# A change to a kernel

A Trainium2 kernel in raw Bass. Each change is traced through the code before it is run; then its result is given, and at the end why.

## The kernel

This version passes the check below. Parts that the changes do not touch are left out, as marked.

~~~python
from contextlib import ExitStack
import concourse.bass as bass
from concourse import mybir
ALU = mybir.AluOpType
ACT = mybir.ActivationFunctionType
AX_X = mybir.AxisListType.X
F32 = mybir.dt.float32
F32R = mybir.dt.float32r
BF16 = mybir.dt.bfloat16
I32 = mybir.dt.int32
P = 128
C_IDENT = 0
# ... lines 13 to 15 left out
C_TILE = 145
# ... lines 17 to 22 left out
class Uses:
    def __init__(self, filled, drained, total, **first):
        self.filled, self.drained, self.total, self.first = filled, drained, total, first
    def before(self, i, use, n=0):
        return i * self.total + (self.first[use] + n + 1)
    def after(self, i, use, n=0):
        return i * self.total + (self.first[use] + n + 2)
    def full(self, i, use, n=0):
        return i * self.total + (self.first[use] + n + 1)
def conv_attn_moe_kernel(nc, x, cst, tri, tokid, pad_ids, wqk, bqk, wvT, bvB, gammaB, wq, bq, lunch, wvD, bvD, wp, bpB,
                         routerT, w13, w2T, out):
    IMAGES, C, N = x.shape
    TILES = N // P
    TOKENS = IMAGES * N
    DQK = 16
    STACK = 4 * DQK
    HEADS = wp.shape[1]
    EXPERTS = routerT.shape[1]
    HID2 = w13.shape[2]
    HID = HID2 // 2
    CHUNK = -(-HID // 3)
    REGION = TOKENS
    FFN_TILES = 2 * TOKENS // P + EXPERTS
# ... lines 46 to 50 left out
    assert GROUPS % 2 == 1
    AHEAD = 6
    H13 = 170
    W_A = HID2 // 2 + 1
# ... lines 55 to 60 stand in the diff
    with ExitStack() as ctx:
        def sb(name, shape, dt=F32):
            return ctx.enter_context(nc.sbuf_tensor(name + "_sb", shape, dt))
        def psum(name, shape):
            return ctx.enter_context(nc.psum_tensor(name, shape, F32))
        def sem(name):
            return ctx.enter_context(nc.semaphore(name))
# ... lines 68 to 70 left out
        wvT_s = sb("wvT_s", [P, C])
        vec_s = sb("vec_s", [P, 2])
        bvB_s = sb("bvB_s", [P, C])
        wq_s = sb("wq_s", [P, HEADS * P])
# ... lines 75 to 88 stand in the diff
        qk_sum = sb("qk_sum", [P, N])
        qk_hi = sb("qk_hi", [P, N], F32R)
        q_stack = sb("q_stack", [STACK + 2, N], F32R)
        k_stack = sb("k_stack", [STACK + 2, N], F32R)
        gbv = sb("gbv", [P, C])
        v_ext = sb("v_ext", [P, TILES, VCOLS])
        xt = sb("xt", [P, TILES, C])
# ... lines 96 to 101 left out
        t1 = sb("t1", [P, TILES, C])
        stats = sb("stats", [P, TILES, 6])
        mean_var = sb("mean_var", [P, TILES, 2])
        var_eps = sb("var_eps", [P, TILES])
        minus_half = sb("minus_half", [P, TILES])
        rstd = sb("rstd", [P, TILES])
        ln1 = sb("ln1", [P, TILES, C])
# ... lines 109 to 123 stand in the diff
        ln2 = sb("ln2", [P, TILES, C])
        small = sb("small", [P, 8, TILES])
        logit = sb("logit", [P, TILES, EXPERTS])
        prob = sb("prob", [P, TILES, EXPERTS])
# ... lines 128 to 132 left out
        both = sb("both", [P, TILES, EXPERTS], BF16)
# ... lines 134 to 176 left out
        y_out = [place_of[:, 4 * h:4 * h + 4, :].rearrange("p n c -> p (n c)") for place_of in (t1, ln1, ln2, xt) for h in range(2)]
        bank_a = [psum(f"bank_a{h}", [P, 512]) for h in range(2)]
        bank_s = [psum(f"bank_s{h}", [P, N]) for h in range(2)]
        bank_c = [psum(f"bank_c{h}", [P, 512]) for h in range(2)]
        loaded = {n: sem(f"{n}_loaded") for n in ("cst", "wqk", "wv", "attn", "router", "w2", "tok")}
        x_loaded, w13_loaded, w13_parts = sem("x_loaded"), sem("w13_loaded"), sem("w13_parts")
# ... lines 183 to 209 stand in the diff
        ids_ready, placed = sem("ids_ready"), sem("placed")
        slot_ready = sem("slot_ready")
        gathered = [sem(f"gathered{k}") for k in range(SLOTS8)]
        scattered = [sem(f"scattered{k}") for k in range(SLOTS8)]
        x_turned, x_hi_ready, x_lo_ready = sem("x_turned"), sem("x_hi_ready"), sem("x_lo_ready")
        h13_ready, silu_ready, hidden_ready = sem("h13_ready"), sem("silu_ready"), sem("hidden_ready")
# ... lines 216 to 222 stand in the diff
                for j in range(groups * SLOTS8):
                    tile(first + j, j % SLOTS8, j)
            begin(0, 1)
            body(0, 1)
            for g in range((GROUPS - 3) // 2):
                begin(g * 2 + 1, 2)
# ... lines 229 to 237 stand in the diff
        def gathered_value(t, k):
            return (t - k) * (16 // SLOTS8) + 16
        scattered_value = gathered_value
        ident = cst_s[:, C_IDENT:C_IDENT + P]
        block = ctx.enter_context(nc.Block())
        @block.sync
        def _(sp):
            sp.dma_start(xc[:], x[0]).then_inc(x_loaded, 16)
            sp.dma_start(wqk_s[:], wqk).then_inc(loaded["wqk"], 16)
            sp.dma_start(vec_s[:, 0:1], bqk).then_inc(loaded["wqk"], 16)
            sp.dma_start(vec_s[:, 1:2], gammaB).then_inc(loaded["wqk"], 16)
            sp.dma_start(cst_s[:], cst).then_inc(loaded["cst"], 16)
            sp.dma_start(tri_s[:], tri).then_inc(loaded["cst"], 16)
            sp.dma_start(wvT_s[:], wvT).then_inc(loaded["wv"], 16)
            sp.dma_start(bvB_s[:], bvB).then_inc(loaded["wv"], 16)
            for dst, src in ((wq_s, wq), (bq_s, bq), (lunch_s, lunch), (wvD_s, wvD), (bvD_s, bvD), (wp_raw, wp), (bpB_s, bpB)):
                sp.dma_start(dst if dst is wp_raw else dst[:], src).then_inc(loaded["attn"], 16)
# ... lines 255 to 279 left out
            for h in range(HALVES):
                for k in range(2):
                    rows = y_dram[k * TOKENS + h * HALF:k * TOKENS + (h + 1) * HALF, :]
# ... lines 283 to 288 left out
        def _(pe):
            def mm(bank, lhsT, rhs, start=True, stop=True):
                return nc.tensor.matmul(bank, lhsT, rhs, start=start, stop=stop)
# ... lines 292 to 324 left out
            def scores_by_key(i, m):
# ... lines 326 to 333 left out
                last.then_inc(s.filled, 1)
            def weigh_values(i, n):
                if n == 0:
                    for s in S:
                        pe.wait_ge(s.drained, s.after(i, "scores", TILES // 2 - 1))
                c = Cb[n % 2]
                pe.wait_ge(c.drained, c.before(i, "pv", n // 2))
# ... lines 341 to 343 left out
                last.then_inc(c.filled, 1)
            def turn_half(bank, src, h):
                for j in range(4):
                    last = nc.tensor.transpose(bank[:, j * C:(j + 1) * C], src[:, 4 * h + j, :], ident)
                return last
            def turn_ln1(i, h):
# ... lines 350 to 386 stand in the diff
                turn_half(bank_a[h], ln2, h).then_inc(A[h].filled, 1)
            def route(i, h):
                if h == 0:
                    pe.wait_ge(A[0].drained, A[0].before(*routed(A[0], i, "route")))
                pe.wait_ge(A[h].drained, A[h].after(*routed(A[h], i, "ln2")))
                for n in range(4 * h, 4 * h + 4):
                    last = mm(bank_a[0][:, n * EXPERTS:(n + 1) * EXPERTS], lnT[:, n * P:(n + 1) * P], routerT_s[:])
                if h == 1:
                    last.then_inc(A[0].filled, 1)
            def rank(i):
                pe.wait_ge(gate_step, i * GATE_STEPS + BOTH_STEP)
                pe.wait_ge(S[0].drained, S[0].before(*routed(S[0], i, "rank")))
                W = TILES * EXPERTS
                flat = both[:].rearrange("p n e -> p (n e)")
                mm(bank_s[0][:, 0:W], tri_s[:, 0:P], flat, stop=False)
                for n in range(1, TILES):
                    mm(bank_s[0][:, n * EXPERTS:W], tri_s[:, P:2 * P], flat[:, 0:W - n * EXPERTS], start=False, stop=False)
                for n in range(TILES):
# ... lines 405 to 412 stand in the diff
                for n in range(TILES):
# ... lines 414 to 419 stand in the diff
                    if not first and n == 4:
                        for h in range(2):
                            route(i - 1, h)
# ... lines 423 to 454 stand in the diff
            project_xt(0)
            pe.wait_ge(loaded["wv"], 32)
            project_v(0)
# ... lines 458 to 467 stand in the diff
            image(IMAGES - 1, last=True)
            for h in range(2):
                turn_ln2(IMAGES - 1, h)
                route(IMAGES - 1, h)
            rank(IMAGES - 1)
            def turn_x(t, k):
                at_least(pe, x_lo_ready, t - 1)
                pe.wait_ge(gathered[k], gathered_value(t, k))
                nc.tensor.transpose(bank_a[k % 2][:, 0:P], x_rows[k], ident).then_inc(x_turned, 1)
            def hidden13(t, k, e):
# ... lines 478 to 480 left out
                for h, cols in enumerate((slice(0, W_A), slice(W_A, HID2))):
                    dst = bank_s[k % 2][:, H13 + cols.start:H13 + cols.stop]
# ... lines 483 to 491 left out
            def result(t, k, e):
                pe.wait_ge(hiddenT_ready, t + 1)
                at_least(pe, y_kept, t)
                for c in range(3):
                    rows = min(CHUNK, HID - c * CHUNK)
# ... lines 497 to 540 left out
        def _(act):
            def stack_sums(i):
                for h in range(2):
                    act.wait_ge(A[h].filled, A[h].full(i, "qk"))
                    act.wait_ge(stack_step, i * STACK_STEPS + 1)
                    nc.scalar.activation(qk_sum[:, h * HALF:(h + 1) * HALF], bank_a[h][:, :], ACT.Identity,
                                         bias=vec_s[:, 0:1]).then_inc(A[h].drained, 1)
            def keep_xt(i):
                for h in range(2):
                    if not isinstance(i, int) or i > 0:
                        act.wait_ge(Cb[h].drained, Cb[h].after(i - 1, "pv", K - 1))
                    act.wait_ge(A[h].filled, A[h].full(i, "xt"))
                    nc.scalar.copy(xt[:, 4 * h:4 * h + 4, :], bank_a[h][:, :].rearrange("p (n c) -> p n c", c=C)).then_inc(A[h].drained, 1)
            def max_rows(i):
                for h in range(2):
                    act.wait_ge(A[h].filled, A[h].full(i, "rows"))
                    nc.scalar.copy(q_stack[STACK:STACK + 2, h * HALF:(h + 1) * HALF],
                                   bank_a[h][STACK:STACK + 2, :]).then_inc(A[h].drained, 1)
            def exps(i, m):
                s = S[m % 2]
                act.wait_ge(s.filled, s.full(i, "scores", m // 2))
                nc.scalar.activation(probs[:, m, :], bank_s[m % 2][:, :], ACT.Exp, scale=DQK ** -0.5).then_inc(s.drained, 1)
            def split_w13(part):
                act.wait_ge(w13_loaded, 16)
# ... lines 565 to 580 stand in the diff
            def gate_exps(i):
                act.wait_ge(gate_step, i * GATE_STEPS + SECOND_STEP)
                nc.scalar.activation(prob[:].rearrange("p n e -> p (n e)"), logit[:].rearrange("p n e -> p (n e)"), ACT.Exp)
                nc.scalar.activation(second[:], lesser[:], ACT.Exp).then_inc(exp_ready, 1)
            def image(i, first=False, last=False):
                if not first:
                    for h in range(2):
                        keep_ln2T(i - 1, h)
                    gate_exps(i - 1)
                if not last:
# ... lines 591 to 603 stand in the diff
            image(0, first=True)
            for i in range(1, IMAGES - 1):
                image(i)
            image(IMAGES - 1, last=True)
            keep_ln2T(IMAGES - 1, 0)
            split_w13(slice(0, 4 * HID2))
# ... lines 610 to 612 left out
            def silu(t, k):
                act.wait_ge(h13_ready, t + 1)
                at_least(act, hidden_ready, t - 1)
                nc.scalar.activation(silu1[k % 2], bank_s[k % 2][:, H13:H13 + HID], ACT.Silu).then_inc(silu_ready, 1)
# ... lines 617 to 642 left out
        def _(dve):
            V = nc.vector
            def step(ins, s, start, n):
                ins.then_inc(s, 1)
                dve.wait_ge(s, start + n)
            def bcast_e(ap):
                return ap.unsqueeze(2).broadcast_to([P, TILES, EXPERTS])
            def make_stacks(i):
                s0 = i * STACK_STEPS + 1
# ... lines 652 to 654 left out
                for k, (dst, lo) in enumerate(((q_stack, 0), (k_stack, STACK))):
                    rows = slice(lo, lo + STACK)
# ... lines 657 to 664 left out
            def row_max(i, n):
                for h in range(2):
                    dve.wait_ge(A[h].filled, A[h].full(i, "scores", n))
                    V.reduce_max(row_max2[:, n, h:h + 1], bank_a[h][:, :], AX_X).then_inc(A[h].drained, 1)
            def negate_max(i):
                s0 = i * MAX_STEPS
                for h in range(2):
                    dve.wait_ge(A[h].drained, A[h].after(i, "scores", TILES - 1))
                step(V.tensor_reduce(neg_max[:], row_max2[:], AX_X, ALU.max, negate=True), max_step, s0, 1)
                step(V.tensor_copy(neg_max_hi[:], neg_max[:]), max_step, s0, 2)
                V.tensor_copy(max_cols[:, :, STACK], neg_max_hi[:].bitcast(F32)).then_inc(max_step, 1)
                V.tensor_tensor(max_cols[:, :, STACK + 1], neg_max[:], neg_max_hi[:].bitcast(F32), ALU.subtract).then_inc(max_step, 1)
            def attended(i, n):
                c = Cb[n % 2]
                dve.wait_ge(c.filled, c.full(i, "pv", n // 2))
                s0 = (i * TILES) + n
                V.reciprocal(rden[:, n:n + 1], bank_c[n % 2][:, C:VCOLS]).then_inc(den_ready, 1)
                dve.wait_ge(den_ready, s0 + 1)
# ... lines 683 to 689 stand in the diff
                V.tensor_scalar(var_eps[:, tiles], mean_var[:, tiles, 1], eps, None, ALU.add).then_inc(norm_step, 1)
            def normalise(i, src, dst, tiles, which):
                dve.wait_ge(rstd_ready, i * 4 + (which + 1))
                for n in range(tiles.start, tiles.stop):
                    last = V.tensor_scalar(dst[:, n, :], src(n), mean_var[:, n, 0:1], rstd[:, n:n + 1], ALU.subtract, ALU.mult)
                last.then_inc(norm_step, 1)
            def t1_stats(i, n):
                c = Cb[n % 2]
                dve.wait_ge(c.drained, c.after(i, "pv", n // 2))
                last = V.bn_stats(stats[:, n, :], t1[:, n, :])
# ... lines 700 to 740 stand in the diff
            def gate_chain(i, from_step):
                done = [from_step]
                def at(ins):
                    done[0] += 1
                    step(ins, gate_step, i * GATE_STEPS, done[0])
                return at
            def shift_logits(i):
                at = gate_chain(i, 0)
                psl = bank_a[0][:, 0:TILES * EXPERTS].rearrange("p (n e) -> p n e", e=EXPERTS)
                dve.wait_ge(A[0].filled, A[0].full(*routed(A[0], i, "route")))
                at(V.tensor_reduce(mx, psl, AX_X, ALU.max))
                V.tensor_tensor(logit[:], psl, bcast_e(mx), ALU.subtract).then_inc(A[0].drained, 1)
                dve.wait_ge(A[0].drained, A[0].after(*routed(A[0], i, "route")))
# ... lines 754 to 779 left out
            def keep_ranks(i):
                at = gate_chain(i, BOTH_STEP)
                W = TILES * EXPERTS
                dve.wait_ge(exp_ready, i + 1)
                dve.wait_ge(S[0].filled, S[0].full(*routed(S[0], i, "rank")))
                at(V.tensor_tensor(logit[:], bank_s[0][:, 0:W].rearrange("p (n e) -> p n e", e=EXPERTS),
                                   base[:].unsqueeze(1).broadcast_to([P, TILES, EXPERTS]), ALU.add))
                V.tensor_tensor(base[:], bank_s[0][:, W:W + EXPERTS], base[:], ALU.add).then_inc(S[0].drained, 1)
            def set_slots(i):
# ... lines 789 to 791 left out
                at(V.tensor_reduce(slot_f, pick[:].rearrange("p k n e -> p (k n) e"), AX_X, ALU.add))
                dve.wait_ge(tok_step, i + 1)
                at(V.tensor_copy(slots[:], slot_f))
            def image(i, first=False, last=False):
                half_a, half_b, t1_tile = slice(0, 4), slice(4, 8), lambda n: t1[:, n, :]
                for n in range(TILES):
# ... lines 798 to 803 stand in the diff
                        norm_vars(i, half_a, 0, 1e-5)
                    if n == 5:
                        if not first:
                            shift_logits(i - 1)
                        normalise(i, t1_tile, ln1, half_a, 0)
                    if n == 6 and not first:
                        pick_first(i - 1)
                t1_stats(i, TILES - 1)
                norm_vars(i, half_b, 4, 1e-5)
# ... lines 813 to 837 stand in the diff
            for bank in (*A, *S, *Cb):
                dve.sem_inc(bank.drained, 1)
            for s, by in ((stack_step, 1), (tok_step, 1), (ln2_stored, 16)):
                dve.sem_inc(s, by)
            dve.wait_ge(loaded["wqk"], 48)
            dve.wait_ge(loaded["cst"], 32)
            dve.wait_ge(loaded["wv"], 32)
            V.tensor_scalar(gbv[:], bvB_s[:], vec_s[:, 1:2], None, ALU.mult).then_inc(consts_made, 1)
# ... lines 846 to 851 left out
            dve.wait_ge(loaded["attn"], 16 * 7)
            V.tensor_scalar(nbq[:], bq_s[:], float(N), None, ALU.mult).then_inc(heads_made, 1)
            V.tensor_reduce(lunch_sum[:], lunch_s[:], AX_X, ALU.add).then_inc(setup, 1)
            V.tensor_copy(base[:], cst_s[:, C_BASE:C_BASE + EXPERTS]).then_inc(setup, 1)
            dve.wait_ge(setup, 2)
            V.tensor_scalar(lunch_sum[:], lunch_sum[:], float(max(P, lunch.shape[1])) ** -0.5, None, ALU.mult).then_inc(heads_made, 1)
            V.tensor_reduce(wp_sum[:], wp_raw.rearrange("p k c -> p c k"), AX_X, ALU.add).then_inc(heads_made, 1)
# ... lines 859 to 868 stand in the diff
            pick_first(IMAGES - 1)
            pick_second(IMAGES - 1)
            def ready_token(t, k):
                V.tensor_scalar(tok_slot[:, k:k + 1], ids[:, bass.ds(t, 1)], TOKENS - 1, None, ALU.bitwise_and).then_inc(slot_ready, 1)
# ... lines 873 to 882 left out
            dve.wait_ge(S[0].filled, S[0].full(*routed(S[0], IMAGES - 1, "rank")))
# ... lines 884 to 893 left out
            expert, before, row = (tile_at[:, k:k + 1] for k in range(3))
# ... lines 895 to 934 left out
            tiles = cst_s[0:1, C_TILE:C_TILE + FFN_TILES]
# ... lines 936 to 975 left out
            def add_first(h):
# ... lines 977 to 981 left out
                last.then_inc(y_added, 1)
            def keep_out(h):
                dve.wait_ge(y_turned, h + 1)
                V.tensor_copy(y_out[h], bank_a[h % 2][:, :]).then_inc(out_kept, 1)
# ... lines 986 to 990 left out
        @block.gpsimd
        def _(pool):
            G = nc.gpsimd
# ... lines 994 to 1008 stand in the diff
            pool.wait_ge(loaded["attn"], 16 * 7)
            pool.wait_ge(loaded["tok"], 16)
# ... lines 1011 to 1022 stand in the diff
                    rstds(i, which)
            image(0, first=True)
            for i in range(1, IMAGES):
                image(i)
            for k, part in enumerate((slice(0, 4 * HID2), slice(4 * HID2, W13))):
                pool.wait_ge(w13_parts, k + 1)
                G.tensor_tensor(w13_lo[:, part], w13_raw[:, part], w13_hi[:, part].bitcast(F32), ALU.subtract).then_inc(w13_low, 1)
# ... lines 1030 to 1039 stand in the diff
                    gather(t + AHEAD, (k + AHEAD) % SLOTS8)
                scatter(t, k)
            pool.wait_ge(ids_stored, 16 * 2 * TILES * (IMAGES - 1))
            pool.wait_ge(ln2_stored, 16 * IMAGES + 16)
            pool.wait_ge(rows_ready, 1)
            G.indirect_dma_start(ids_rows[:], None, ids_dram.rearrange("(a b) c -> a (b c)", b=P),
                                 bass.IndirectOffsetOnAxis(ap=tile_row[0:FFN_TILES, :], axis=0)).then_inc(ids_loaded, 16)
# ... lines 1047 to 1050 left out
def host_layout(np, ml, d):
# ... lines 1052 to 1054 left out
    tiles = n // P
# ... lines 1056 to 1060 left out
    ident = np.eye(P, dtype=np.float32)
# ... lines 1062 to 1072 left out
    rows = np.arange(P)
# ... lines 1074 to 1114 left out
~~~

## The check

Each version is built for the chip and then run in the instruction-level simulator with its race detector on. The run must end, and the outputs must be finite and agree with the reference within bounds. A version can fail by a data race, a semaphore race, a deadlock, NaN or inf, wrong values, a read of memory that it has not written, or a refusal by the build. The simulator fills memory that was never written with NaN and refuses most reads of bytes that still belong to an earlier tile.

## Change 1, to the kernel above

~~~diff
--- before.py
+++ after.py
@@ -55,6 +55,8 @@
     SLOTS = pad_ids.shape[0] * pad_ids.shape[1]
     HALF = N // 2
     VCOLS = C + 1
+    RING = 4
+    PAIRS = HEADS // 2
     ids_dram = nc.dram_tensor("ids_dram", [SLOTS, 1], I32, kind="Internal").ap()
     ln2_dram = nc.dram_tensor("ln2_dram", [TOKENS, C], F32, kind="Internal").ap()
     y_dram = nc.dram_tensor("y_dram", [RESULTS, C], F32, kind="Internal").ap()
@@ -75,14 +77,16 @@
         bq_s = sb("bq_s", [P, HEADS])
         lunch_s = sb("lunch_s", [P, lunch.shape[1]])
         wvD_s = sb("wvD_s", [P, HEADS, C])
+        wv_hi = sb("wv_hi", [P, HEADS * C], F32R)
+        wv_lo = sb("wv_lo", [P, HEADS * C], F32R)
         bvD_s = sb("bvD_s", [P, HEADS])
         wp_hi = sb("wp_hi", [P, HEADS, C], F32R)
         wp_lo = sb("wp_lo", [P, HEADS, C], F32R)
         bpB_s = sb("bpB_s", [P, C])
         routerT_s = sb("routerT_s", [P, EXPERTS])
-        weights = sb("weights", [P, 2 * HEADS * HEADS * C])
-        weff_hi, weff_lo = (weights[:, k * HEADS * HEADS * C:(k + 1) * HEADS * HEADS * C].bitcast(F32R)
-                            .rearrange("p (k h c) -> p k h c", h=HEADS, c=C) for k in range(2))
+        weights = sb("weights", [P, 2 * EXPERTS * HID2])
+        vh_hi, vh_lo = (weights[:, k * RING * N:(k + 1) * RING * N].bitcast(F32R)
+                        .rearrange("p (h n) -> p h n", n=N) for k in range(2))
         W13 = EXPERTS * HID2
         w13_hi, w13_lo = (weights[:, k * W13:(k + 1) * W13].bitcast(F32R) for k in range(2))
         xc = sb("xc", [P, N])
@@ -109,15 +113,17 @@
         lnT = sb("lnT", [P, N])
         lnT_hi = sb("lnT_hi", [P, N], F32R)
         lnT_lo = sb("lnT_lo", [P, N], F32R)
+        outT = lnT
+        def by_stride(half, h):
+            return half[:].rearrange("c (k p) -> c p k", k=HEADS)[:, h * (P // 2):(h + 1) * (P // 2), :]
         ln1_sum = sb("ln1_sum", [P, 2])
         nbq = sb("nbq", [P, HEADS])
         lunch_sum = sb("lunch_sum", [P, 1])
         qsum = sb("qsum", [P, HEADS])
         g_head = sb("g_head", [P, HEADS])
-        g_wv = qk_hi[:].bitcast(F32).rearrange("p (h c) -> p h c", c=C)
-        g_wv_hi = sb("g_wv_hi", [P, HEADS, C], F32R)
-        g_wv_lo = sb("g_wv_lo", [P, HEADS, C], F32R)
         g_bv = sb("g_bv", [P, HEADS])
+        bp_col = sb("bp_col", [P, 1])
+        out_bias = sb("out_bias", [P, HEADS])
         wp_sum = sb("wp_sum", [P, C])
         t2 = sb("t2", [P, IMAGES * TILES, C])
         wp_raw = t2[:, (IMAGES - 1) * TILES:IMAGES * TILES, :]
@@ -183,27 +189,28 @@
         ids_cleared = sem("ids_cleared")
         consts_made, pool_made = sem("consts_made"), sem("pool_made")
         K = TILES // 2
-        A = [Uses(sem("a_filled0"), sem("a_drained0"), 6 + TILES, qk=0, xt=1, v=2, scores=3, rows=3 + TILES, ln2=4 + TILES, route=5 + TILES),
-             Uses(sem("a_filled1"), sem("a_drained1"), 5 + TILES, qk=0, xt=1, v=2, scores=3, rows=3 + TILES, ln2=4 + TILES)]
-        S = [Uses(sem("s_filled0"), sem("s_drained0"), K + 1 + HEADS // 2, scores=0, rank=K, weff=K + 1),
-             Uses(sem("s_filled1"), sem("s_drained1"), K + HEADS // 2, scores=0, weff=K)]
+        A = [Uses(sem("a_filled0"), sem("a_drained0"), 7 + TILES, qk=0, xt=1, v=2, scores=3, rows=3 + TILES, turned=4 + TILES, ln2=5 + TILES, route=6 + TILES),
+             Uses(sem("a_filled1"), sem("a_drained1"), 6 + TILES, qk=0, xt=1, v=2, scores=3, rows=3 + TILES, turned=4 + TILES, ln2=5 + TILES)]
+        S = [Uses(sem("s_filled0"), sem("s_drained0"), K + 1 + HEADS // 2, scores=0, rank=K, vh=K + 1),
+             Uses(sem("s_filled1"), sem("s_drained1"), K + HEADS // 2, scores=0, vh=K)]
         Cb = [Uses(sem("c_filled0"), sem("c_drained0"), K + 3, pv=0, ln1=K, qsum=K + 1, attn=K + 2),
-              Uses(sem("c_filled1"), sem("c_drained1"), K + 2, pv=0, ln1=K, attn=K + 1)]
+              Uses(sem("c_filled1"), sem("c_drained1"), K + 3, pv=0, ln1=K, bias=K + 1, attn=K + 2)]
         def routed(bank, i, use):
             past = isinstance(i, int) and i == IMAGES - 1
-            first = bank.first["ln2" if "ln2" in bank.first else "rank"]
+            first = bank.first["turned" if "turned" in bank.first else "rank"]
             return i + 1, use, -first if past else 0
         stack_step, max_step = sem("stack_step"), sem("max_step")
         norm_step, gate_step = sem("norm_step"), sem("gate_step")
         rstd_ready, exp_ready = sem("rstd_ready"), sem("exp_ready")
         ln2_stored, ids_stored = sem("ln2_stored"), sem("ids_stored")
-        STACK_STEPS, MAX_STEPS, NORM_STEPS, GATE_STEPS = 3, 4, 24, 23
+        STACK_STEPS, MAX_STEPS, NORM_STEPS, GATE_STEPS = 3, 4, 16, 23
         LN1_STEP, SECOND_STEP, BOTH_STEP, SLOT_STEP = 8, 6, 11, 15
-        LN2_STEP = (20, 24)
-        G_STEP = (13, 16)
-        setup, den_ready, tok_step, bias_added = sem("setup"), sem("den_ready"), sem("tok_step"), sem("bias_added")
-        heads_made, weff_high, lnT_split = sem("heads_made"), sem("weff_high"), sem("lnT_split")
-        MAX_BESIDE = [[0], [1], [2], [3], [4], [5], [6], [7]]
+        LN2_STEP = (12, 16)
+        setup, den_ready, tok_step = sem("setup"), sem("den_ready"), sem("tok_step")
+        heads_made, vh_high, lnT_high, lnT_low = sem("heads_made"), sem("vh_high"), sem("lnT_high"), sem("lnT_low")
+        wv_turned, wv_high, g_step, bias_ready = sem("wv_turned"), sem("wv_high"), sem("g_step"), sem("bias_ready")
+        G_STEPS = 3
+        MAX_BESIDE = [[], [], [0], [1], [2], [3], [4, 5], [6, 7]]
         table_ready, table_step = sem("table_ready"), sem("table_step")
         rows_ready, ids_loaded, ids_exact, ids_turned = sem("rows_ready"), sem("ids_loaded"), sem("ids_exact"), sem("ids_turned")
         w13_low = sem("w13_low")
@@ -216,7 +223,7 @@
         hidden_turned, hiddenT_ready = sem("hidden_turned"), sem("hiddenT_ready")
         y_ready, y_kept = sem("y_ready"), sem("y_kept")
         y_loaded = [sem(f"y_loaded{h}") for h in range(HALVES)]
-        y_added, y_scaled, y_turned, waits_passed = sem("y_added"), sem("y_scaled"), sem("y_turned"), sem("waits_passed")
+        y_added, y_scaled, y_turned = sem("y_added"), sem("y_scaled"), sem("y_turned")
         out_kept, out_stored = sem("out_kept"), sem("out_stored")
         def experts_loop(eng, tile, begin=lambda group, groups: None):
             def body(first, groups):
@@ -229,9 +236,6 @@
                 body(g * (2 * SLOTS8) + SLOTS8, 2)
             begin(GROUPS - 2, 2)
             body((GROUPS - 2) * SLOTS8, 2)
-        def wait_apart(eng, s, value):
-            eng.wait_ge(s, value)
-            eng.sem_inc(waits_passed, 1)
         def at_least(eng, s, value):
             if not isinstance(value, int) or value > 0:
                 eng.wait_ge(s, value)
@@ -350,37 +354,56 @@
                 pe.wait_ge(norm_step, i * NORM_STEPS + LN1_STEP // 2 * (h + 1))
                 pe.wait_ge(Cb[h].drained, Cb[h].before(i, "ln1"))
                 turn_half(bank_c[h], ln1, h).then_inc(Cb[h].filled, 1)
+            def turn_wv():
+                pe.wait_ge(loaded["attn"], 16 * 7)
+                for h in range(2):
+                    for j in range(4):
+                        last = nc.tensor.transpose(bank_c[h][:, j * C:(j + 1) * C], wvD_s[:, 4 * h + j, :], ident)
+                    last.then_inc(wv_turned, 1)
+                nc.tensor.transpose(bank_s[0][:, 0:P], bpB_s[:], ident).then_inc(wv_turned, 1)
             def head_sums(i):
                 for h in range(2):
                     pe.wait_ge(Cb[h].drained, Cb[h].after(i, "ln1"))
                 for hd in range(HEADS):
                     last = mm(bank_c[0][:, 2 * hd:2 * hd + 2], wq_s[:, hd * P:(hd + 1) * P], ln1_sum[:, :])
                 last.then_inc(Cb[0].filled, 1)
-            def head_weight(i, hd):
-                pe.wait_ge(norm_step, i * NORM_STEPS + G_STEP[hd // 4])
+            def head_values(i, hd):
                 s = S[hd % 2]
-                pe.wait_ge(s.drained, s.before(i, "weff", hd // 2))
-                for h in range(2):
-                    for n, (g, w) in enumerate(((g_wv_hi, wp_hi), (g_wv_hi, wp_lo), (g_wv_lo, wp_hi))):
-                        last = mm(bank_s[hd % 2][:, h * HALF:(h + 1) * HALF], g[:, hd, :],
-                                  w[:, 4 * h:4 * h + 4, :].rearrange("p k c -> p (k c)"), start=(n == 0), stop=(n == 2))
+                pe.wait_ge(s.drained, s.before(i, "vh", hd // 2))
+                if hd == 0:
+                    pe.wait_ge(lnT_high, 2 * i + 2)
+                for n, (w, t) in enumerate(((wv_hi, lnT_hi), (wv_lo, lnT_hi), (wv_hi, lnT_lo))):
+                    if hd == 0 and n == 2:
+                        pe.wait_ge(lnT_low, 2 * i + 2)
+                    for h in range(2):
+                        last = mm(bank_s[hd % 2][:, h * HALF:(h + 1) * HALF], w[:, hd * C:(hd + 1) * C], t[:, h * HALF:(h + 1) * HALF],
+                                  start=(n == 0), stop=(n == 2))
                 last.then_inc(s.filled, 1)
             def biases(i):
-                for h in range(2):
-                    pe.wait_ge(Cb[h].drained, Cb[h].before(i, "attn"))
-                    for hd in range(4):
-                        mm(bank_c[h][:, hd * C:(hd + 1) * C], g_bv[:, 4 * h + hd:4 * h + hd + 1].broadcast_to([P, P]),
-                           wp_sum[:], start=(hd == 0), stop=False)
-            def linear_attention(i, h, k):
-                if k == 0:
-                    pe.wait_ge(lnT_split, 2 * i + 2)
+                pe.wait_ge(g_step, i * G_STEPS + G_STEPS)
+                pe.wait_ge(Cb[1].drained, Cb[1].before(i, "bias"))
+                mm(bank_c[1][:, 0:HEADS], wp_sum[:], g_bv[:]).then_inc(Cb[1].filled, 1)
+            def project_heads(i, pair, ks):
+                h, r = pair // 2, pair % 2
+                if ks.start == 0:
                     for s in S:
-                        pe.wait_ge(s.drained, s.after(i, "weff", 2 * h + 1))
-                for n, (t, w) in enumerate(((lnT_hi, weff_hi), (lnT_hi, weff_lo), (lnT_lo, weff_hi))):
-                    last = mm(bank_c[h][:, :], t[:, k:N:HEADS], w[:, k, 4 * h:4 * h + 4, :].rearrange("p h c -> p (h c)"),
-                              start=False, stop=(k == HEADS - 1 and n == 2))
-                if k == HEADS - 1:
+                        pe.wait_ge(s.drained, s.after(i, "vh", pair))
+                    if r == 0:
+                        pe.wait_ge(Cb[h].drained, Cb[h].before(i, "attn"))
+                dst = bank_c[h][:, r * 2 * P:(r + 1) * 2 * P]
+                for k in ks:
+                    for n, (w, v) in enumerate(((wp_hi, vh_hi), (wp_lo, vh_hi), (wp_hi, vh_lo))):
+                        last = mm(dst, w[:, k, :], v[:, 2 * r:2 * r + 2, k * P:(k + 1) * P],
+                                  start=(k == 0 and n == 0), stop=(k == HEADS - 1 and n == 2))
+                if r == 1 and ks.stop == HEADS:
                     last.then_inc(Cb[h].filled, 1)
+            def turn_out(i, h):
+                pe.wait_ge(Cb[h].drained, Cb[h].after(i, "attn"))
+                pe.wait_ge(A[h].drained, A[h].before(*routed(A[h], i, "turned")))
+                for j in range(4):
+                    n = 4 * h + j
+                    last = nc.tensor.transpose(bank_a[h][:, j * C:(j + 1) * C], outT[:, n * P:(n + 1) * P], ident)
+                last.then_inc(A[h].filled, 1)
             def turn_ln2(i, h):
                 pe.wait_ge(norm_step, i * NORM_STEPS + LN2_STEP[h])
                 pe.wait_ge(A[h].drained, A[h].before(*routed(A[h], i, "ln2")))
@@ -405,8 +428,8 @@
                     last = mm(bank_s[0][:, W:W + EXPERTS], tri_s[:, P:2 * P], both[:, n, :], start=False, stop=(n == TILES - 1))
                 last.then_inc(S[0].filled, 1)
             def pass_routing():
-                for bank, uses in ((A[0], 2), (A[1], 1), (S[0], 1)):
-                    pe.wait_ge(bank.drained, bank.before(0, "rank" if bank is S[0] else "ln2"))
+                for bank, uses in ((A[0], 3), (A[1], 2), (S[0], 1)):
+                    pe.wait_ge(bank.drained, bank.before(0, "rank" if bank is S[0] else "turned"))
                     pe.sem_inc(bank.filled, uses)
                     pe.sem_inc(bank.drained, uses)
             def image(i, first=False, last=False):
@@ -414,6 +437,8 @@
                     weigh_values(i, n)
                     if first and n == 0:
                         pass_routing()
+                    if not first and n == 0:
+                        turn_out(i - 1, 1)
                     if not first and n == 3:
                         for h in range(2):
                             turn_ln2(i - 1, h)
@@ -423,32 +448,35 @@
                 if not last:
                     project_qk(i + 1)
                     project_xt(i + 1)
-                if first:
-                    pe.wait_ge(loaded["attn"], 16 * 7)
-                    pe.wait_ge(heads_made, 5)
                 turn_ln1(i, 0)
                 if not first:
                     rank(i - 1)
                 turn_ln1(i, 1)
-                head_sums(i)
                 if not last:
                     project_v(i + 1)
-                for hd in range(HEADS):
-                    head_weight(i, hd)
+                head_values(i, 0)
+                head_sums(i)
+                head_values(i, 1)
+                for hd in range(2, HEADS):
                     if not last:
                         for n in MAX_BESIDE[hd]:
                             scores_by_query(i + 1, n)
+                    head_values(i, hd)
+                    if hd == 2:
+                        biases(i)
                     if hd == 3:
-                        biases(i)
-                    if hd >= 4:
-                        for k in (2 * (hd - 4), 2 * (hd - 4) + 1):
-                            linear_attention(i, 0, k)
+                        project_heads(i, 0, range(HEADS))
+                    if hd == 5:
+                        project_heads(i, 1, range(HEADS))
                 if not last:
                     max_rows(i + 1)
+                turn_out(i, 0)
                 for k in range(HEADS):
-                    linear_attention(i, 1, k)
+                    project_heads(i, 2 + k // 4, range(k % 4 * 2, k % 4 * 2 + 2))
                     if not last:
                         scores_by_key(i + 1, k)
+                if last:
+                    turn_out(i, 1)
             pe.wait_ge(loaded["wqk"], 48)
             project_qk(0)
             pe.wait_ge(loaded["cst"], 32)
@@ -458,10 +486,13 @@
             pe.wait_ge(consts_made, 4)
             for n in range(TILES):
                 scores_by_query(0, n)
+            turn_wv()
             max_rows(0)
+            pe.wait_ge(wv_high, 3)
             for m in range(TILES):
                 scores_by_key(0, m)
             pe.wait_ge(loaded["router"], 16)
+            pe.wait_ge(heads_made, 7)
             image(0, first=True)
             for i in range(1, IMAGES - 1):
                 image(i)
@@ -565,16 +596,26 @@
                 for c in Cb:
                     act.wait_ge(c.filled, c.full(IMAGES - 1, "attn"))
                 nc.scalar.copy(w13_hi[:, part], w13_raw[:, part]).then_inc(w13_parts, 1)
+            def keep_wv():
+                for h in range(2):
+                    act.wait_ge(wv_turned, h + 1)
+                    nc.scalar.copy(wv_hi[:, h * HALF:(h + 1) * HALF], bank_c[h][:, :]).then_inc(wv_high, 1)
+                act.wait_ge(wv_turned, 3)
+                nc.scalar.copy(bp_col[:], bank_s[0][:, 0:1]).then_inc(wv_high, 1)
             def keep_ln1T(i):
                 for h in range(2):
                     act.wait_ge(Cb[h].filled, Cb[h].full(i, "ln1"))
+                    nc.scalar.copy(by_stride(lnT_hi, h), bank_c[h][:, :].rearrange("c (p k) -> c p k", k=HEADS)).then_inc(lnT_high, 1)
+                for h in range(2):
+                    act.wait_ge(lnT_low, 2 * i + h + 1)
                     nc.scalar.activation(lnT[:, h * HALF:(h + 1) * HALF], bank_c[h][:, :], ACT.Identity,
                                          accum_out=ln1_sum[:, h:h + 1]).then_inc(Cb[h].drained, 1)
-            def keep_weff(i):
+            def keep_head_values(i):
+                act.wait_ge(g_step, i * G_STEPS + 2)
                 for hd in range(HEADS):
                     s = S[hd % 2]
-                    act.wait_ge(s.filled, s.full(i, "weff", hd // 2))
-                    nc.scalar.copy(weff_hi[:, :, hd, :], bank_s[hd % 2][:, :].rearrange("p (k c) -> p k c", c=C)).then_inc(weff_high, 1)
+                    act.wait_ge(s.filled, s.full(i, "vh", hd // 2))
+                    nc.scalar.activation(vh_hi[:, hd % RING, :], bank_s[hd % 2][:, :], ACT.Copy, scale=g_head[:, hd:hd + 1]).then_inc(vh_high, 1)
             def keep_ln2T(i, h):
                 act.wait_ge(A[h].filled, A[h].full(*routed(A[h], i, "ln2")))
                 nc.scalar.copy(lnT[:, h * HALF:(h + 1) * HALF], bank_a[h][:, :]).then_inc(A[h].drained, 1)
@@ -591,13 +632,14 @@
                     stack_sums(i + 1)
                     keep_xt(i + 1)
                 keep_ln1T(i)
-                keep_weff(i)
+                keep_head_values(i)
                 if not last:
                     max_rows(i + 1)
                     for m in range(TILES):
                         exps(i + 1, m)
             stack_sums(0)
             keep_xt(0)
+            keep_wv()
             max_rows(0)
             for m in range(TILES):
                 exps(0, m)
@@ -683,7 +725,7 @@
                 V.scalar_tensor_tensor(out=t1[:, n, :], in0=bank_c[n % 2][:, 0:C], scalar=rden[:, n:n + 1],
                                        in1=xt[:, n, :], op0=ALU.mult, op1=ALU.add).then_inc(c.drained, 1)
             def norm_vars(i, tiles, first, eps):
-                wait_apart(dve, norm_step, i * NORM_STEPS + (first + 1))
+                dve.wait_ge(norm_step, i * NORM_STEPS + (first + 1))
                 for n in range(tiles.start, tiles.stop):
                     last = V.bn_aggr(mean_var[:, n, :], stats[:, n, :])
                 step(last, norm_step, i * NORM_STEPS, first + 2)
@@ -700,41 +742,46 @@
                 if n % 4 == 3:
                     last.then_inc(norm_step, 1)
             def head_weights(i):
-                s0 = i * NORM_STEPS
+                s0 = i * G_STEPS
                 dve.wait_ge(Cb[0].filled, Cb[0].full(i, "qsum"))
                 V.tensor_reduce(qsum[:], bank_c[0][:, 0:2 * HEADS].rearrange("p (h t) -> p h t", t=2), AX_X, ALU.add).then_inc(Cb[0].drained, 1)
                 dve.wait_ge(Cb[0].drained, Cb[0].after(i, "qsum"))
-                step(V.tensor_tensor(qsum[:], qsum[:], nbq[:], ALU.add), norm_step, s0, 9)
-                step(V.tensor_scalar(g_head[:], qsum[:], lunch_sum[:, 0:1], None, ALU.mult), norm_step, s0, 10)
-                V.tensor_tensor(g_bv[:], g_head[:], bvD_s[:], ALU.mult)
-                for half in range(2):
-                    hs = slice(4 * half, 4 * half + 4)
-                    step(V.tensor_tensor(g_wv[:, hs], wvD_s[:, hs], g_head[:, hs].unsqueeze(2).broadcast_to([P, 4, C]), ALU.mult),
-                         norm_step, s0, 11 + 3 * half)
-                    step(V.tensor_copy(g_wv_hi[:, hs], g_wv[:, hs]), norm_step, s0, 12 + 3 * half)
-                    V.tensor_tensor(g_wv_lo[:, hs], g_wv[:, hs], g_wv_hi[:, hs].bitcast(F32), ALU.subtract).then_inc(norm_step, 1)
-            def low_weff(i, hd):
+                step(V.tensor_tensor(qsum[:], qsum[:], nbq[:], ALU.add), g_step, s0, 1)
+                step(V.tensor_scalar(g_head[:], qsum[:], lunch_sum[:, 0:1], None, ALU.mult), g_step, s0, 2)
+                V.tensor_tensor(g_bv[:], g_head[:], bvD_s[:], ALU.mult).then_inc(g_step, 1)
+            def low_lnT(i):
+                for h in range(2):
+                    dve.wait_ge(lnT_high, 2 * i + h + 1)
+                    V.tensor_tensor(by_stride(lnT_lo, h), bank_c[h][:, :].rearrange("c (p k) -> c p k", k=HEADS),
+                                    by_stride(lnT_hi, h).bitcast(F32), ALU.subtract).then_inc(lnT_low, 1)
+            def low_head_values(i, hd):
                 s = S[hd % 2]
-                dve.wait_ge(weff_high, i * HEADS + (hd + 1))
-                V.tensor_tensor(weff_lo[:, :, hd, :], bank_s[hd % 2][:, :].rearrange("p (k c) -> p k c", c=C),
-                                weff_hi[:, :, hd, :].bitcast(F32), ALU.subtract).then_inc(s.drained, 1)
-            def linear_attended(i):
-                dve.wait_ge(bias_added, i + 1)
-                for h in range(2):
-                    dve.wait_ge(Cb[h].filled, Cb[h].full(i, "attn"))
-                    V.tensor_tensor(t2[:, bass.ds(i * TILES + 4 * h, 4), :], bank_c[h][:, :].rearrange("p (n c) -> p n c", c=C),
-                                    t1[:, 4 * h:4 * h + 4, :], ALU.add).then_inc(Cb[h].drained, 1)
-                    wait_apart(dve, Cb[h].drained, Cb[h].after(i, "attn"))
-                    for n in range(4 * h, 4 * h + 4):
-                        last = V.bn_stats(stats[:, n, :], t2[:, bass.ds(i * TILES + n, 1), :])
-                    last.then_inc(norm_step, 1)
-                    norm_vars(i, slice(4 * h, 4 * h + 4), 16 + 4 * h, 1e-5)
-                    if h == 0:
-                        norm2(i, 0)
+                dve.wait_ge(vh_high, i * HEADS + (hd + 1))
+                V.scalar_tensor_tensor(out=vh_lo[:, hd % RING, :], in0=bank_s[hd % 2][:, :], scalar=g_head[:, hd:hd + 1],
+                                       in1=vh_hi[:, hd % RING, :].bitcast(F32), op0=ALU.mult, op1=ALU.subtract).then_inc(s.drained, 1)
+            def keep_bias(i):
+                dve.wait_ge(Cb[1].filled, Cb[1].full(i, "bias"))
+                V.tensor_scalar(out_bias[:], bank_c[1][:, 0:HEADS], bp_col[:, 0:1], None, ALU.add).then_inc(Cb[1].drained, 1)
+            def keep_outT(i, h):
+                if h == 0:
+                    dve.wait_ge(Cb[1].drained, Cb[1].after(i, "bias"))
+                dve.wait_ge(Cb[h].filled, Cb[h].full(i, "attn"))
+                V.tensor_tensor(outT[:, h * HALF:(h + 1) * HALF].rearrange("c (n p) -> c n p", p=P), bank_c[h][:, :].rearrange("c (n p) -> c n p", p=P),
+                                out_bias[:, 4 * h:4 * h + 4].unsqueeze(2).broadcast_to([P, 4, P]), ALU.add).then_inc(Cb[h].drained, 1)
+            def linear_attended(i, h):
+                use = routed(A[h], i, "turned")
+                dve.wait_ge(A[h].filled, A[h].full(*use))
+                V.tensor_tensor(t2[:, i * TILES + 4 * h:i * TILES + 4 * h + 4, :], bank_a[h][:, :].rearrange("p (n c) -> p n c", c=C),
+                                t1[:, 4 * h:4 * h + 4, :], ALU.add).then_inc(A[h].drained, 1)
+                dve.wait_ge(A[h].drained, A[h].after(*use))
+                for n in range(4 * h, 4 * h + 4):
+                    last = V.bn_stats(stats[:, n, :], t2[:, i * TILES + n, :])
+                last.then_inc(norm_step, 1)
+                norm_vars(i, slice(4 * h, 4 * h + 4), 8 + 4 * h, 1e-5)
             def norm2(i, h):
                 if h == 0:
-                    wait_apart(dve, ln2_stored, 16 * i + 16)
-                normalise(i, lambda n: t2[:, bass.ds(i * TILES + n, 1), :], ln2, slice(4 * h, 4 * h + 4), 2 + h)
+                    dve.wait_ge(ln2_stored, 16 * i + 16)
+                normalise(i, lambda n: t2[:, i * TILES + n, :], ln2, slice(4 * h, 4 * h + 4), 2 + h)
             mx, z, wmax, den = (small[:, k, :] for k in range(4))
             rev = cst_s[:, C_RANK:C_RANK + EXPERTS].unsqueeze(1).broadcast_to([P, TILES, EXPERTS])
             flat = "p n e -> p (n e)"
@@ -798,6 +845,8 @@
                     attended(i, n)
                     if n >= 1:
                         t1_stats(i, n - 1)
+                    if n == 0 and not first:
+                        linear_attended(i - 1, 1)
                     if n == 1 and not first:
                         norm2(i - 1, 1)
                     if n == 4:
@@ -813,25 +862,33 @@
                 if not first:
                     pick_second(i - 1)
                 normalise(i, t1_tile, ln1, half_b, 1)
+                if not first:
+                    keep_ranks(i - 1)
+                low_lnT(i)
                 if not last:
                     make_stacks(i + 1)
-                if not first:
-                    keep_ranks(i - 1)
                 head_weights(i)
                 if not last:
                     keep_v(i + 1)
-                for hd in range(HEADS):
+                low_head_values(i, 0)
+                low_head_values(i, 1)
+                for hd in range(2, HEADS):
                     if not last:
                         for n in MAX_BESIDE[hd]:
                             row_max(i + 1, n)
-                        if MAX_BESIDE[hd] and MAX_BESIDE[hd][-1] == TILES - 1:
-                            negate_max(i + 1)
-                    low_weff(i, hd)
-                    if hd == 1 and not first:
+                    if hd == 3:
+                        keep_bias(i)
+                    low_head_values(i, hd)
+                    if hd == 3 and not first:
                         set_slots(i - 1)
-                linear_attended(i)
+                if not last:
+                    negate_max(i + 1)
+                keep_outT(i, 0)
+                linear_attended(i, 0)
+                norm2(i, 0)
                 if not first and not last:
                     set_gates(i - 1)
+                keep_outT(i, 1)
             V.memset(max_cols[:], 0.0).then_inc(consts_made, 1)
             V.memset(v_ext[:, :, C:VCOLS], 1.0).then_inc(consts_made, 1)
             V.memset(k_stack[STACK:STACK + 2, :].bitcast(F32), 1.0).then_inc(consts_made, 1)
@@ -859,10 +916,14 @@
             V.tensor_copy(wp_hi[:], wp_raw).then_inc(heads_made, 1)
             dve.wait_ge(heads_made, 4)
             V.tensor_tensor(wp_lo[:], wp_raw, wp_hi[:].bitcast(F32), ALU.subtract).then_inc(heads_made, 1)
+            dve.wait_ge(wv_high, 3)
+            for h in range(2):
+                V.tensor_tensor(wv_lo[:, h * HALF:(h + 1) * HALF], bank_c[h][:, :], wv_hi[:, h * HALF:(h + 1) * HALF].bitcast(F32), ALU.subtract).then_inc(heads_made, 1)
             image(0, first=True)
             for i in range(1, IMAGES - 1):
                 image(i)
             image(IMAGES - 1, last=True)
+            linear_attended(IMAGES - 1, 1)
             norm2(IMAGES - 1, 1)
             set_gates(IMAGES - 2)
             shift_logits(IMAGES - 1)
@@ -994,15 +1055,15 @@
             G.memset(minus_half[:], -0.5).then_inc(pool_made, 1)
             pool.wait_ge(pool_made, 1)
             def rstds(i, which):
-                tiles, step_ready = slice(4 * (which % 2), 4 * (which % 2) + 4), (3, 7, 19, 23)[which]
+                tiles, step_ready = slice(4 * (which % 2), 4 * (which % 2) + 4), (3, 7, 11, 15)[which]
                 pool.wait_ge(norm_step, i * NORM_STEPS + step_ready)
                 G.tensor_tensor(rstd[:, tiles], var_eps[:, tiles], minus_half[:, tiles], ALU.pow).then_inc(rstd_ready, 1)
             def scatter_ids(i):
-                wait_apart(pool, gate_step, i * GATE_STEPS + SLOT_STEP)
+                pool.wait_ge(gate_step, i * GATE_STEPS + SLOT_STEP)
                 for k in range(2 * TILES):
                     G.indirect_dma_start(ids_dram, bass.IndirectOffsetOnAxis(ap=slots[:, k:k + 1], axis=0),
                                          tok[:, k:k + 1], None).then_inc(ids_stored, 16)
-                wait_apart(pool, ids_stored, 16 * 2 * TILES * (i + 1))
+                pool.wait_ge(ids_stored, 16 * 2 * TILES * (i + 1))
                 G.tensor_scalar(tok[:], tok[:], float(N), None, ALU.add).then_inc(tok_step, 1)
                 pool.wait_ge(tok_step, i + 2)
             pool.wait_ge(ids_cleared, 16)
@@ -1011,12 +1072,6 @@
             def image(i, first=False):
                 for which in range(2):
                     rstds(i, which)
-                for h in range(2):
-                    wait_apart(pool, Cb[h].drained, Cb[h].after(i, "ln1"))
-                G.tensor_copy(lnT_hi[:], lnT[:]).then_inc(lnT_split, 1)
-                pool.wait_ge(lnT_split, 2 * i + 1)
-                G.tensor_tensor(lnT_lo[:], lnT[:], lnT_hi[:].bitcast(F32), ALU.subtract).then_inc(lnT_split, 1)
-                G.tensor_tensor(t1[:], t1[:], bpB_s[:].unsqueeze(1).broadcast_to([P, TILES, C]), ALU.add).then_inc(bias_added, 1)
                 if not first:
                     scatter_ids(i - 1)
                 for which in range(2, 4):
@@ -1030,10 +1085,10 @@
             def gather(t, k):
                 if not isinstance(t, int) or t >= SLOTS8:
                     pool.wait_ge(x_turned, t - (SLOTS8 - 1))
-                wait_apart(pool, slot_ready, t + 1)
+                pool.wait_ge(slot_ready, t + 1)
                 G.indirect_dma_start(x_rows[k], None, ln2_dram, bass.IndirectOffsetOnAxis(ap=tok_slot[:, k:k + 1], axis=0)).then_inc(gathered[k], 16)
             def scatter(t, k):
-                wait_apart(pool, y_kept, t + 1)
+                pool.wait_ge(y_kept, t + 1)
                 G.indirect_dma_start(y_dram, bass.IndirectOffsetOnAxis(ap=id_slot[:, k:k + 1], axis=0), y_rows[k], None).then_inc(scattered[k], 16)
             def tile(t, k, j):
                 if not isinstance(t, int) or t + AHEAD < FFN_TILES:
~~~

### Trace

1. Hunks in order.
 - Constants: RING=4 and PAIRS.
 - Buffers: adds wv_hi/wv_lo; `weights` is resized and now holds vh_hi/vh_lo; outT aliases lnT; adds by_stride, bp_col and out_bias; drops g_wv, g_wv_hi and g_wv_lo.
 - Use tables: A gains "turned", S has "vh" for "weff", Cb[1] gains "bias". NORM_STEPS is 16, and there are new semaphores and a new MAX_BESIDE.
 - wait_apart becomes a plain wait.
 - PE: turn_wv, head_values, biases, project_heads, turn_out, new order.
 - ACT: keep_wv, keep_ln1T with an extra copy, keep_head_values.
 - DVE: low_lnT, low_head_values, keep_bias, keep_outT, linear_attended per half, new order.
 - Pool: lnT split and t1 bias add removed; rstds thresholds 3, 7, 11, 15.

2. Geometry. bank_c[h] is 512 columns and holds 4 transposes of C, so C=128, HALF=512, N=1024, TILES=8 and K=4. HEADS*C = 1024 fits turn_wv. `H13 = 170` and W_A = HID2//2+1 put the split at column 512 if HID2=682. vh needs 2*4*1024 = 8192 floats of `weights`. With 8 experts it has 2*8*682 = 10912. EXPERTS is not printed, but `slice(4 * HID2, W13)` shows it exceeds 4, and 8 is consistent. SBUF: wv_hi/wv_lo replace g_wv_hi/g_wv_lo byte for byte, and `weights` shrinks from 16384 floats.

3. Mathematics. Old: lnT columns p*8+k times weff[k, head]. New: by_stride places token p*8+k at column k*128+p. For half h, p runs 64h..64h+63, matching bank_c[h] columns (p k). wv_hi holds [c, d] per head, so head_values gives [d, token]. Scaling by g_head[d] is per partition. project_heads sums wp[:,k,:] against columns k*P..(k+1)*P, giving [C, 2 heads x 128]; head hd is tile n=hd. turn_out transposes tile n back. Bias: `mm(bank_c[1][:, 0:HEADS], wp_sum[:], g_bv[:])` is [c, hd], plus bp_col, column 0 of the transposed bpB. These equal the old terms.

4. Norm steps. Half a: 1 stats, 2, 3, 4 normalise; half b: 5 to 8. linear_attended(i,0) gives 9, 10, 11 and norm2 gives 12. h=1 gives 13, 14, 15 and norm2 16. These match LN2_STEP (12,16) and Pool's 3, 7, 11, 15. Steps 13 to 16 of image i-1 come at n=0 and n=1 of image i, before t1_stats(i,3) increments at n=4. The order stays monotone.

5. Does delaying linear_attended(i-1,1) let t1 be overwritten? attended(i,0) writes t1 tile 0 first, while the delayed read takes tiles 4 to 7. Those are overwritten at n≥4, after DVE's wait on `A[h].drained` that follows the read in linear_attended. stats and mean_var entries 4 to 7 are also free until then.

6. A counts. A[0] total is 15: qk 0, xt 1, v 2, scores 3..10, rows 11, turned 12, ln2 13, route 14. A[1] total is 14. pass_routing adds 3 and 2 for image 0. turn_out(0,0) is use (1, turned), after rows(1), which PE issues just before it. For the last image, n=-12 gives before = IMAGES*15+1, exactly the drained count after all earlier uses.

7. S and Cb counts. S[0] is 4+1+4=9, S[1] is 8. vh uses 0..3 serve heads 0,2,4,6 and 1,3,5,7. Cb[0] is pv 0..3, ln1 4, qsum 5, attn 6, total 7. Cb[1] is the same with bias at 5. Each has one filled and one drained increment; for Cb[h] attn the filled comes only at r==1, ks.stop==8.

8. Ring of 4: can ACT overwrite slot 0 for head 4 while pair 0 is read? ACT waits for S[0].filled vh 2, attached to head_values(4), issued after project_heads(0). Matmuls complete in program order, per the Trainium skill's TensorE page. Head 6 likewise follows pair 1. In the next image head 0 follows pair 2. DVE writes vh_lo only after vh_high.

9. PSUM accumulation. In bank_c[h], pair r=1 begins with start=True after pair r=0 has finished its stop. The Trainium skill's PSUM page says the start clears written bits over the bank, not data, so the finished 256 columns survive. head_values keeps two open groups in bank_s, but at columns 0:512 and 512:1024, two different banks.

10. Bank collisions in keep_ln1T. ACT copies bank_c[0], then bank_c[1]. DVE reads bank_c[0] after lnT_high 2i+1 and bank_c[1] after 2i+2. ACT rereads bank_c[0] only after lnT_low 2i+1, and bank_c[1] after 2i+2. No overlap per bank. head_sums then waits both Cb ln1 drains, covering ln1_sum.

11. lnT as outT. keep_outT writes after Cb[h].filled attn, which follows head_sums' waits on the ACT writes of lnT. Previous reader route(i-1) is earlier on PE. turn_out waits for `Cb[h].after(i, "attn")`. keep_ln2T waits for the ln2 transposes, issued after both turn_out calls; in the last image turn_out(i,1) stands before turn_ln2. Ordered.

12. Scalars. g_head is ready at g_step 2, which ACT awaits. DVE passed the same step. g_bv increments to 3 and biases waits for 3. out_bias is written with Cb[1].drained and keep_outT(h=0) waits for it. The next image's g_head write follows all vh_high waits. Removed Pool waits guarded only its removed lnT and t1 work.

13. Setup. turn_wv writes bank_c and bank_s[0]. Their printed later users are scores_by_key(0), behind `pe.wait_ge(wv_high, 3)`, and weigh_values(0), behind heads_made 7. heads_made counts nbq, lunch_sum, wp_sum, wp_hi, wp_lo, two wv_lo: 7. DVE's wv_lo reads follow wv_high 3, so ACT is finished. DVE lines 846-851 are left out; no reversal of order shows.

14. Deadlock in a middle image. DVE keep_ranks(i-1) now precedes make_stacks(i+1). PE rank follows project_qk, project_xt and turn_ln1(i,0), whose drains come from ACT and earlier DVE work; stack_sums(i+1) needs only make_stacks(i). low_lnT needs turn_ln1(i,1), next on PE. head_values(1) precedes scores 0 as low_head_values(1) precedes row_max 0. biases after head 2 meets keep_bias before low 3. negate_max meets max_rows, then turn_out(i,0) meets keep_outT(i,0). No cycle.

15. Tail. split_w13 overwrites vh after both Cb attn fills, so every project_heads has finished reading.

16. Operand legality. scalar_tensor_tensor has one PSUM tensor, one SBUF tensor and a [P,1] scalar. ACT Copy takes a [P,1] scale, which the ScalarE page describes as a pointer operand. The moving operand of project_heads is [P,2,128] against an output of 256 columns: equal element counts, one bank. Whether the builder compares shapes beyond counts the Trainium skill does not say. The F32R operands are written as F32R.

17. Forecast. No fault followed from the printed lines. The riskiest access is the reuse of ring slot 0 by head 4, closed by `last.then_inc(s.filled, 1)` after project_heads(0). The remaining doubt is the 3-D moving operand and the left-out lines. A pass is expected.

Verdict before the run: it passes the check (chance of passing: 82 in 100).

### Result

The version passed the check. It also gave the right result on a Trainium2 chip.

## Why change 1 passed

A near version failed with a data race:

~~~text
PsumBankConflict: PSUM bank conflict (core 0): PE WRITE(bank_c0) and the earlier DVE READ(bank_c0) both use PSUM bank 6, partitions 0-31, and nothing orders them: the earlier instruction is DVE instruction #37 and engine PE is only synchronized with DVE instructions through #29.
Prior Instruction I-7284 : DVE TensorTensor wait:S[wv_high]>=3 out=[dt.float32r@wv_lo_sb_set:[[1024, 128], [1, 512]]] in=[dt.float32@bank_c0_set:[[512, 128], [1, 512]], dt.float32@wv_hi_sb_set:[[1024, 128], [1, 512]]] op=AluOpType.subtract  update:S[heads_made]++1
[cut]
~~~

From that version to this one (the hunks that bear on the fault; 5 others are left out):

~~~diff
--- before.py
+++ after.py
@@ -449,6 +449,4 @@
                     project_qk(i + 1)
                     project_xt(i + 1)
-                if first:
-                    pe.wait_ge(heads_made, 8)
                 turn_ln1(i, 0)
                 if not first:
@@ -495,4 +493,5 @@
                 scores_by_key(0, m)
             pe.wait_ge(loaded["router"], 16)
+            pe.wait_ge(heads_made, 7)
             image(0, first=True)
             for i in range(1, IMAGES - 1):
@@ -921,5 +920,4 @@
             for h in range(2):
                 V.tensor_tensor(wv_lo[:, h * HALF:(h + 1) * HALF], bank_c[h][:, :], wv_hi[:, h * HALF:(h + 1) * HALF].bitcast(F32), ALU.subtract).then_inc(heads_made, 1)
-            dve.sem_inc(heads_made, 1)
             image(0, first=True)
             for i in range(1, IMAGES - 1):
~~~

The easiest place to break was the borrowing of `bank_c` in setup. `turn_wv` puts transposed weights there, and DVE reads them late to form `wv_lo`. That read raises only `heads_made`, never `Cb[h].drained`. `weigh_values(0, 0)` waits on `c.before(i, "pv", n // 2)`, which is 1, and `dve.sem_inc(bank.drained, 1)` already supplied that, so this wait does not cover the read.

What covers it is `pe.wait_ge(heads_made, 7)` before `image(0, first=True)`. The seven increments are nbq, lunch_sum, wp_sum, wp_hi, wp_lo and two `wv_lo` subtractions, so PE cannot write either bank until both reads have completed.

The near version waited for 8 inside `image`, just before `turn_ln1(i, 0)`, after the value-weighing loop. Its message names DVE instruction #37, a subtract from `bank_c0` with `update:S[heads_made]++1`, and says PE was synchronized with DVE only through #29. The PE instruction is cut; it is likely the first `weigh_values` matmul into that bank. The deciding rule, in the message and in the Trainium skill's PSUM page, is that two engines' accesses to one bank and quadrant must be ordered.

The trace in hindsight. Step 13 decided it: it lists the later users of the borrowed banks, puts `weigh_values(0)` "behind heads_made 7", and counts seven increments, which recount correctly. Step 17 called ring slot 0 the riskiest access, while the neighbouring run broke at the `wv_lo` read that step 13 had closed. Step 2 took 8 experts as a guess, since EXPERTS is not printed, and step 13 passed over the left-out DVE lines. The result settles step 16's doubt: the build accepts the moving operand of shape [P, 2, 128] against 256 output columns. It also shows that the left-out lines hide no failure the check detects.

To carry over. When setup code borrows a PSUM bank outside its filled/drained counts, check that the bank's next writer waits for the last borrowed read, and that this wait stands before the first write and not merely before a later use of the results.
